# A change to a kernel

A Trainium2 kernel in Tile. Each change is traced through the code before it is run; then its result is given, and at the end why.

## The inputs

From the reference program:

~~~python
kernel_name = 'mk_vit_tower_d1_tok_img256_e98e00'
~~~

The reference program's inputs, by name, type and shape:

~~~text
x: float32 [4, 64, 512, 64]
L0_tok_W: float32 [256, 1152]
L0_attn_Wq: float32 [256, 256]
L0_attn_bq: float32 [256]
L0_attn_Wk: float32 [256, 256]
L0_attn_bk: float32 [256]
L0_attn_Wv: float32 [256, 256]
L0_attn_bv: float32 [256]
L0_attn_decay: float32 [256]
L0_attn_ln1_g: float32 [256]
L0_attn_ln1_b: float32 [256]
L0_attn_W1: float32 [1024, 256]
L0_attn_b1: float32 [1024]
L0_attn_W2: float32 [256, 1024]
L0_attn_b2: float32 [256]
L0_attn_ln2_g: float32 [256]
L0_attn_ln2_b: float32 [256]
L0_ffn_router_w: float32 [8, 256]
L0_ffn_w1: float32 [8, 256, 256]
L0_ffn_b1: float32 [8, 256]
L0_ffn_w2: float32 [8, 256, 256]
L0_ffn_b2: float32 [8, 256]
~~~

## The kernel

This version passes the check below.

~~~python
from contextlib import ExitStack
from itertools import zip_longest
import numpy as np
import concourse.bass as bass
import concourse.tile as tile
from concourse import mybir
from concourse.bass import ts
from concourse.masks import make_identity
from concourse._compat import with_exitstack
F32 = mybir.dt.float32
I32 = mybir.dt.int32
U16 = mybir.dt.uint16
AF = mybir.ActivationFunctionType
ALU = mybir.AluOpType
AX = mybir.AxisListType
P = 128
PATCH, STRIDE = 16, 8
NF = PATCH // 2 + 1
EPS = 1e-5
TERMS = list(range(NF)) + [NF + f for f in range(1, NF - 1)]
BQ, BK, BV, DEC, G1, B1, G2, B2, MB1, EB1 = 0, 2, 4, 6, 8, 10, 12, 14, 16, 24
@with_exitstack
def vit_tower_kernel(
    ctx: ExitStack,
    tc: tile.TileContext,
    x: bass.AP,
    coef: bass.AP,
    wtok: bass.AP,
    wqkv: bass.AP,
    vecs: bass.AP,
    w1: bass.AP,
    w2: bass.AP,
    mb2: bass.AP,
    rw: bass.AP,
    wex: bass.AP,
    route_c: bass.AP,
    out: bass.AP,
):
    nc = tc.nc
    B, NBLK, _, XW = x.shape
    D = wtok.shape[1]
    C = P // 2
    H = w1.shape[1]
    E = rw.shape[1]
    KD, KH = D // P, H // P
    J = STRIDE // 2
    TT = 4
    BLK = TT * P
    U = TT // 2
    NV = 8
    NQ = XW // (J * NV) // TT
    NT = len(TERMS)
    S = 2 * P
    NW = wex.shape[1]
    NB = B * NBLK
    NTOK = NB * BLK
    RW = D + 4
    FIRST, DIFF, SECOND, NUMBER = D, D + 1, D + 2, D + 3
    NS = NB - 1
    PERB = 2 * BLK // S
    FULL = [max(0, PERB * n - (E - 1)) for n in range(NS)]
    FULL.append(PERB * NS + E - 1)
    REG = NTOK + S
    SPARE = E - 1
    ROWS = E * REG + SPARE * S
    KMAX = FULL[NS] - FULL[NS - 1]
    const = ctx.enter_context(tc.tile_pool(name="const", bufs=1))
    early = ExitStack()
    emb = early.enter_context(tc.tile_pool(name="emb", bufs=1, side="right"))
    xpool = early.enter_context(tc.tile_pool(name="xp", bufs=1, side="right"))
    def load_x(i):
        xb = xpool.tile([P, XW], F32, name="xb")
        nc.sync.dma_start(out=xb, in_=x[i // NBLK, i % NBLK])
        return xb
    wu = emb.tile([P, 5, J, D], F32)
    with tc.tile_pool(name="prep", bufs=1) as prep:
        cf = prep.tile([P, 8, NT], F32)
        nc.sync.dma_start(out=cf, in_=coef)
        wf = prep.tile([P, NT, D], F32)
        wv = wtok.rearrange("(r c) d -> c r d", c=C)
        for h in range(2):
            rows = slice(h * C, (h + 1) * C)
            nc.sync.dma_start(out=wf[rows, 0:NF, :], in_=wv[:, 0:NF, :])
            nc.sync.dma_start(out=wf[rows, NF:NT, :], in_=wv[:, NF + 1 : 2 * NF - 1, :])
        xs = {0: load_x(0)}
        freq = list(range(NF)) + list(range(1, NF - 1))
        for odd in range(2):
            terms = [r for r in range(NT) if freq[r] % 2 == odd]
            for j in range(J):
                to = wu[:, 1 + odd, j, :]
                for r in terms:
                    if r == terms[0]:
                        nc.vector.tensor_scalar(to, wf[:, r, :], cf[:, j, r : r + 1], None, ALU.mult)
                    else:
                        nc.vector.scalar_tensor_tensor(to, wf[:, r, :], cf[:, j, r : r + 1], to, ALU.mult, ALU.add)
        nc.vector.scalar_tensor_tensor(wu[:, 3], wu[:, 1], 3.0, wu[:, 2], ALU.mult, ALU.subtract)
        nc.vector.tensor_tensor(wu[:, 0], wu[:, 1], wu[:, 2], ALU.add)
        nc.vector.tensor_tensor(wu[:, 4], wu[:, 1], wu[:, 2], ALU.subtract)
    vec = const.tile([P, vecs.shape[1]], F32)
    nc.sync.dma_start(out=vec, in_=vecs)
    wqkv_sb = const.tile([P, 3, KD, D], F32)
    nc.sync.dma_start(out=wqkv_sb, in_=wqkv.rearrange("w (k p) d -> p w k d", p=P))
    w1_sb = const.tile([P, KD, H], F32)
    nc.sync.dma_start(out=w1_sb, in_=w1.rearrange("(k p) h -> p k h", p=P))
    w2_sb = const.tile([P, KH, D], F32)
    nc.sync.dma_start(out=w2_sb, in_=w2.rearrange("(k p) d -> p k d", p=P))
    rw_sb = const.tile([P, KD, E], F32)
    nc.sync.dma_start(out=rw_sb, in_=rw.rearrange("(k p) e -> p k e", p=P))
    mb2_sb = const.tile([P, D], F32)
    nc.sync.dma_start(out=mb2_sb, in_=mb2.partition_broadcast(P))
    rc = const.tile([P, 2, P], F32)
    nc.sync.dma_start(out=rc, in_=route_c)
    ident = const.tile([P, P], F32)
    make_identity(nc, ident)
    mhalf = const.tile([P, 2, TT], F32)
    nc.gpsimd.memset(mhalf, -0.5)
    key0 = const.tile([P, TT, E], F32)
    for e in range(E):
        nc.gpsimd.memset(key0[:, :, e : e + 1], float(E - e))
    tile_f = const.tile([1, KMAX], F32)
    nc.gpsimd.iota(tile_f, pattern=[[1, KMAX]], base=0, channel_multiplier=0, allow_small_or_imprecise_dtypes=True)
    ones_e = const.tile([1, E], F32)
    nc.gpsimd.memset(ones_e, 1.0)
    euler = const.tile([P, TT], F32)
    nc.gpsimd.memset(euler, float(np.e))
    first = const.tile([P, E + 1], F32)
    for e in range(E + 1):
        nc.gpsimd.memset(first[:, e : e + 1], float(e * REG))
    cnt = const.tile([P, E], F32)
    nc.gpsimd.tensor_copy(cnt, first[:, :E])
    taken = const.tile([1, E], F32)
    nc.gpsimd.memset(taken, 0.0)
    none = const.tile([P, 2, RW], F32)
    nc.gpsimd.memset(none, 0.0)
    nc.gpsimd.iota(
        none[:, :, NUMBER : NUMBER + 1].bitcast(I32), pattern=[[1, 2]], base=NTOK, channel_multiplier=2
    )
    dram = ctx.enter_context(tc.tile_pool(name="dram", bufs=1, space=bass.MemoryType.DRAM))
    one = ctx.enter_context(tc.tile_pool(name="one", bufs=1))
    two = ctx.enter_context(tc.tile_pool(name="two", bufs=2))
    three = ctx.enter_context(tc.tile_pool(name="three", bufs=3))
    four = ctx.enter_context(tc.tile_pool(name="four", bufs=4))
    six = ctx.enter_context(tc.tile_pool(name="six", bufs=6))
    five = ctx.enter_context(tc.tile_pool(name="five", bufs=5))
    twelve = ctx.enter_context(tc.tile_pool(name="twelve", bufs=12))
    small = ctx.enter_context(tc.tile_pool(name="small", bufs=2))
    p_mm = ctx.enter_context(tc.tile_pool(name="p_mm", bufs=4, space=bass.MemoryType.PSUM))
    p_tm = ctx.enter_context(tc.tile_pool(name="p_tm", bufs=3, space=bass.MemoryType.PSUM))
    p_sm = ctx.enter_context(tc.tile_pool(name="p_sm", bufs=1, space=bass.MemoryType.PSUM))
    def fold(w, g, b, to):
        n, M = w.shape[1], w.shape[3] // P
        ps = p_sm.tile([P, n * M], F32, name="sm")
        for i in range(n):
            for m in range(M):
                for k in range(KD):
                    nc.tensor.matmul(
                        ps[:, i * M + m : i * M + m + 1],
                        lhsT=w[:, i, k, ts(m, P)],
                        rhs=vec[:, b + k : b + k + 1],
                        start=k == 0,
                        stop=k == KD - 1,
                    )
        nc.vector.tensor_tensor(vec[:, to : to + n * M], vec[:, to : to + n * M], ps, ALU.add)
        for k in range(KD):
            nc.scalar.mul(w[:, :, k, :], w[:, :, k, :], vec[:, g + k : g + k + 1])
    class Norm:
        def __init__(self):
            self.st = small.tile([P, TT, 6], F32, name="st")
            self.mv = small.tile([P, TT, 2], F32, name="mv")
        def stats(self, src, t):
            nc.vector.bn_stats(self.st[:, t, :], src[:, t, :])
            nc.vector.bn_aggr(self.mv[:, t, :], self.st[:, t, :])
        def factors_here(self):
            self.rstd = small.tile([P, 1, TT], F32, name="rstd1")
            y, var, t = self.rstd[:, 0, :], self.mv[:, :, 1], self.st[:, :, 0]
            bits = y.bitcast(I32)
            nc.vector.tensor_scalar(var, var, EPS, None, ALU.add)
            nc.vector.tensor_scalar(bits, var.bitcast(I32), 1, None, ALU.arith_shift_right)
            nc.vector.tensor_scalar(bits, bits, -1.0, float(0x5F375A00), ALU.mult, ALU.add)
            for _ in range(3):
                nc.vector.tensor_tensor(t, y, y, ALU.mult)
                nc.vector.scalar_tensor_tensor(t, t, -0.5, var, ALU.mult, ALU.mult)
                nc.vector.scalar_tensor_tensor(y, t, 1.5, y, ALU.add, ALU.mult)
        def factors(self, twice=False):
            n = 2 if twice else 1
            self.rstd = small.tile([P, n, TT], F32, name=f"rstd{n}")
            nc.gpsimd.tensor_scalar(self.rstd[:, 0, :], self.mv[:, :, 1], EPS, None, ALU.add)
            if twice:
                nc.gpsimd.tensor_scalar(
                    self.rstd[:, 1, :], self.mv[:, :, 1], 1.0 + EPS, EPS * EPS, ALU.mult, ALU.add
                )
            nc.gpsimd.tensor_tensor(self.rstd, self.rstd, mhalf[:, 0:n, :], ALU.pow)
        def apply(self, dst, src, i=0):
            for t in range(TT):
                nc.vector.tensor_scalar(
                    dst[:, t, :D],
                    src[:, t, :],
                    self.mv[:, t, 0:1],
                    self.rstd[:, i, t : t + 1],
                    ALU.subtract,
                    ALU.mult,
                )
    def to_features(dst, src):
        for k in range(KD):
            ps = p_mm.tile([P, BLK], F32, name="mm")
            for t in range(TT):
                nc.tensor.transpose(ps[:, ts(t, P)], src[:, t, ts(k, P)], ident)
            nc.scalar.copy(dst[:, k, :], ps)
    def halves(a):
        return [a.bitcast(U16)[:, :, i : 2 * D : 2] for i in (1, 0)]
    class Turn:
        def split(self, src):
            planes = one.tile([P, TT, 2 * D], U16, name="planes")
            for i, half in enumerate(halves(src)):
                nc.scalar.copy(planes[:, :, i * D : (i + 1) * D], half)
            self.start([planes.rearrange("p t d -> p (t d)")])
        def start(self, planes):
            self.turned = one.tile([P, TT, 2, KD, P], U16, name="turned")
            n = TT // len(planes)
            for j, plane in enumerate(planes):
                to = self.turned[:, j * n : (j + 1) * n]
                nc.sync.dma_start(out=to.rearrange("p t i k q -> p (t i k) q"), in_=plane, transpose=True)
        def join(self, dst, copy):
            for k in range(KD):
                to = dst[:, k, :].bitcast(U16).rearrange("p (t q i) -> p i t q", t=TT, i=2)
                for i in range(2):
                    copy(to[:, 1 - i], self.turned[:, :, i, k, :])
    def feature_mm(w, rhs, m):
        ps = p_mm.tile([P, BLK], F32, name="mm")
        for k in range(KD):
            nc.tensor.matmul(ps, lhsT=w[:, k, ts(m, P)], rhs=rhs[:, k, :], start=k == 0, stop=k == KD - 1)
        return ps
    def rows_of(i):
        return out[ts(i, BLK), :].rearrange("(q t) d -> q t d", q=P)
    carry = const.tile([P, KD], F32)
    class Block:
        def __init__(self, i):
            self.i = i
        def differences(self, xb):
            w = J * NV
            s0 = xb[:, : w * (NQ + 1)].rearrange("p (w n) -> p w n", n=NQ + 1)
            s1, s2, s3 = [
                xb[:, w * (NQ * r + 1) : w * (NQ * (r + 1) + 1)].rearrange("p (w n) -> p w n", n=NQ)
                for r in range(1, TT)
            ]
            self.xv = emb.tile([P, 5, w, NQ], F32, name="xv")
            v = [self.xv[:, i] for i in range(5)]
            def more(to, a, by, b):
                nc.vector.scalar_tensor_tensor(to, a, by, b, ALU.mult, ALU.add)
            def less(to, a, b):
                nc.vector.tensor_tensor(to, a, b, ALU.subtract)
            less(v[1], s3, s2)
            less(v[2], s2, s1)
            more(v[2], v[2], -2.0, v[1])
            more(v[1], s1, -2.0, v[1])
            less(v[3], s3, s1)
            less(v[0], s0[:, :, :NQ], s2)
            more(v[0], v[0], 2.0, v[3])
            less(v[4], s0[:, :, 1:], s2)
            more(v[4], v[3], -2.0, v[4])
        def embed(self):
            xv = self.xv.rearrange("p i (j w) n -> p i j (w n)", j=J)
            self.h = three.tile([P, TT, D], F32, name="h")
            h = [self.h[:, t, :] for t in range(TT)]
            def products(which):
                ps = p_tm.tile([P, 2, D], F32, name="tm")
                for n, i in enumerate(which):
                    for j in range(J):
                        nc.tensor.matmul(
                            ps[:, n, :], lhsT=xv[:, i, j, :], rhs=wu[:, i, j, :], start=j == 0, stop=j == J - 1
                        )
                return ps
            def scaled(to, a, by, b, op):
                nc.vector.scalar_tensor_tensor(to, a, by, b, ALU.mult, op)
            ab = emb.tile([P, 2, D], F32, name="ab")
            nc.scalar.copy(ab, products((1, 2)))
            a, b = ab[:, 0, :], ab[:, 1, :]
            p, q = h[0], h[3]
            scaled(p, b, 1.0 / 3, a, ALU.add)
            scaled(q, b, -1.0 / 3, a, ALU.add)
            yield
            ps = products((3, 0))
            c, m0 = ps[:, 0, :], ps[:, 1, :]
            norm = Norm()
            scaled(h[2], c, 2.0 / 3, p, ALU.subtract)
            scaled(h[1], c, 1.0 / 3, q, ALU.subtract)
            scaled(h[0], m0, 0.5, p, ALU.subtract)
            scaled(h[0], c, 1.0 / 6, h[0], ALU.add)
            scaled(h[3], c, 4.0 / 3, q, ALU.subtract)
            for t in range(TT - 1):
                norm.stats(self.h, t)
            yield
            nc.vector.tensor_tensor(h[3], products((4,))[:, 0, :], h[3], ALU.add)
            norm.stats(self.h, TT - 1)
            norm.factors(twice=True)
            yield
            self.z = one.tile([P, TT, D], F32, name="z")
            self.zz = one.tile([P, TT, D], F32, name="zz")
            norm.apply(self.zz, self.h, 1)
            norm.apply(self.z, self.h, 0)
        def split1(self):
            self.turn = Turn()
            self.turn.split(self.zz)
        def features1(self):
            self.hT = two.tile([P, KD, BLK], F32, name="hT")
            if self.i == 0:
                to_features(self.hT, self.zz)
                return
            self.turn.join(self.hT, nc.vector.tensor_copy)
        def retention(self, m):
            if m == 0:
                self.kv = one.tile([P, KD, BLK], F32, name="kv")
                self.ret = one.tile([P, KD, BLK], F32, name="ret")
            ks = two.tile([P, BLK], F32, name="ks")
            at = slice(m, m + 1)
            def tiles_order(a):
                return a.rearrange("p (r w) -> p w r", r=TT)
            def own_order(a):
                return a.rearrange("p (w r) -> p w r", r=TT)
            pk = feature_mm(wqkv_sb[:, 1], self.hT, m)
            nc.scalar.activation(own_order(ks), tiles_order(pk), AF.Identity, bias=vec[:, BK + m : BK + m + 1])
            pv = feature_mm(wqkv_sb[:, 2], self.hT, m)
            nc.vector.scalar_tensor_tensor(
                own_order(self.kv[:, m, :]),
                tiles_order(pv),
                vec[:, BV + m : BV + m + 1],
                own_order(ks),
                ALU.add,
                ALU.mult,
            )
            nc.vector.tensor_tensor_scan(
                ks,
                vec[:, DEC + m : DEC + m + 1].to_broadcast([P, BLK]),
                self.kv[:, m, :],
                0.0 if self.i % NBLK == 0 else carry[:, at],
                ALU.mult,
                ALU.add,
            )
            nc.vector.tensor_copy(carry[:, at], ks[:, BLK - 1 : BLK])
            pq = feature_mm(wqkv_sb[:, 0], self.hT, m)
            nc.vector.scalar_tensor_tensor(
                tiles_order(self.ret[:, m, :]),
                tiles_order(pq),
                vec[:, BQ + m : BQ + m + 1],
                own_order(ks),
                ALU.add,
                ALU.mult,
            )
        def residual(self):
            norm = Norm()
            for u in range(U):
                ps = p_tm.tile([P, 2, D], F32, name="tm")
                for i in range(2):
                    for k in range(KD):
                        nc.tensor.transpose(
                            ps[:, i, ts(k, P)], self.ret[:, k, ts(2 * u + i, P)], ident
                        )
                nc.vector.tensor_tensor(self.z[:, ts(u, 2), :], ps, self.z[:, ts(u, 2), :], ALU.add)
                for i in range(2):
                    norm.stats(self.z, 2 * u + i)
            norm.factors_here()
            self.zz = one.tile([P, TT, D], F32, name="zz")
            norm.apply(self.zz, self.z)
        def sum_up(self):
            nc.vector.tensor_tensor(self.h, self.h, self.z, ALU.add)
            nc.vector.tensor_tensor(self.h, self.h, mb2_sb.unsqueeze(1).to_broadcast([P, TT, D]), ALU.add)
        def split2(self):
            self.turn = Turn()
            self.turn.split(self.zz)
        def features2(self):
            self.hT = two.tile([P, KD, BLK], F32, name="hT")
            if self.i in (0, NS):
                to_features(self.hT, self.zz)
                return
            self.turn.join(self.hT, nc.scalar.copy)
        def mlp_in(self, m):
            if m == 0:
                self.aT = one.tile([P, KH, BLK], F32, name="aT")
            ps = feature_mm(w1_sb, self.hT, m)
            nc.scalar.activation(self.aT[:, m, :], ps, AF.Relu, bias=vec[:, MB1 + m : MB1 + m + 1])
        def mlp_out(self, u):
            if u == 0:
                self.norm = Norm()
            ps = p_tm.tile([P, 2, D], F32, name="tm")
            for i in range(2):
                for k in range(KH):
                    nc.tensor.matmul(
                        ps[:, i, :],
                        lhsT=self.aT[:, k, ts(u * 2 + i, P)],
                        rhs=w2_sb[:, k, :],
                        start=k == 0,
                        stop=k == KH - 1,
                    )
            nc.vector.tensor_tensor(self.h[:, ts(u, 2), :], ps, self.h[:, ts(u, 2), :], ALU.add)
            for i in range(2):
                self.norm.stats(self.h, u * 2 + i)
            if u == U - 1:
                self.norm.factors_here() if self.i >= NS - 1 else self.norm.factors()
                self.tok = one.tile([P, TT, D], F32, name="tok")
                self.norm.apply(self.tok, self.h)
                if self.i == NS:
                    nc.vector.tensor_tensor(self.h, self.h, self.tok, ALU.add)
                    return
                mean, rstd = self.norm.mv[:, :, 0], self.norm.rstd[:, 0, :]
                self.by = small.tile([P, 2, TT], F32, name="by")
                nc.vector.tensor_scalar(self.by[:, 0, :], rstd, 1.0, None, ALU.add)
                nc.vector.scalar_tensor_tensor(self.by[:, 1, :], mean, -1.0, rstd, ALU.mult, ALU.mult)
        def store(self):
            by = self.by
            for t in range(TT):
                nc.scalar.activation(
                    self.h[:, t, :],
                    self.h[:, t, :],
                    AF.Identity,
                    bias=by[:, 1, t : t + 1],
                    scale=by[:, 0, t : t + 1],
                )
            self.stored = nc.sync.dma_start(out=rows_of(self.i), in_=self.h)
            unordered("sums", self.stored, ())
        def rows(self):
            self.row = two.tile([P, TT, RW], I32, name="row")
            for i, half in enumerate(halves(self.tok)):
                nc.scalar.copy(self.row.bitcast(U16)[:, :, i * D : (i + 1) * D], half)
            nc.gpsimd.iota(
                self.row[:, :, NUMBER : NUMBER + 1],
                pattern=[[1, TT]],
                base=self.i * BLK,
                channel_multiplier=TT,
            )
        def turn3(self):
            self.turn = Turn()
            self.turn.start([self.row.bitcast(U16)[:, t, : 2 * D] for t in range(TT)])
        def join3(self):
            self.tokT = one.tile([P, KD, BLK], F32, name="tokT")
            self.turn.join(self.tokT, nc.vector.tensor_copy)
        def features3(self):
            self.tokT = one.tile([P, KD, BLK], F32, name="tokT")
            to_features(self.tokT, self.tok)
        def logits(self, t):
            if t == 0:
                self.lg = p_sm.tile([P, TT, E], F32, name="sm")
            for k in range(KD):
                nc.tensor.matmul(
                    self.lg[:, t, :],
                    lhsT=self.tokT[:, k, ts(t, P)],
                    rhs=rw_sb[:, k, :],
                    start=k == 0,
                    stop=k == KD - 1,
                )
        def choose(self):
            ps = self.lg
            shape = [P, TT, E]
            def wide(a):
                return a.unsqueeze(2).to_broadcast(shape)
            lg = small.tile(shape, F32, name="lg")
            top = small.tile([P, TT], F32, name="top")
            if self.i == NS:
                first_key = small.tile([P, TT], F32, name="first_key")
            else:
                first_key = self.row.bitcast(F32)[:, :, FIRST]
            nc.vector.tensor_copy(lg, ps)
            nc.vector.tensor_reduce(top, lg, AX.X, ALU.max)
            nc.vector.tensor_tensor(lg, lg, wide(top), ALU.subtract)
            key = small.tile(shape, F32, name="key")
            self.oh = oh = small.tile([P, 2, TT, E], F32, name="oh")
            nc.vector.scalar_tensor_tensor(key, lg, 0.0, key0, ALU.is_equal, ALU.mult)
            nc.vector.tensor_reduce(first_key, key, AX.X, ALU.max)
            nc.vector.tensor_tensor(oh[:, 0], key, wide(first_key), ALU.is_equal)
            nc.vector.scalar_tensor_tensor(lg, oh[:, 0], -3.0e38, lg, ALU.mult, ALU.add)
            second = small.tile([P, TT], F32, name="second")
            nc.vector.tensor_reduce(second, lg, AX.X, ALU.max)
            nc.vector.tensor_tensor(key, lg, wide(second), ALU.is_equal)
            nc.vector.tensor_tensor(key, key, key0, ALU.mult)
            nc.vector.tensor_reduce(top, key, AX.X, ALU.max)
            nc.vector.tensor_tensor(oh[:, 1], key, wide(top), ALU.is_equal)
            self.both = small.tile(shape, F32, name="both")
            nc.vector.tensor_tensor(self.both, oh[:, 0], oh[:, 1], ALU.add)
            self.ex = small.tile([P, TT], F32, name="ex")
            nc.gpsimd.tensor_tensor(self.ex, euler, second, ALU.pow)
        def weights(self, diff, second):
            share = small.tile([P, TT], F32, name="share")
            nc.vector.tensor_scalar(share, self.ex, 1.0, None, ALU.add)
            nc.vector.reciprocal(share, share)
            nc.vector.tensor_tensor(second, share, self.ex, ALU.mult)
            nc.vector.tensor_tensor(diff, share, second, ALU.subtract)
        def combine(self):
            diff = small.tile([P, TT], F32, name="diff")
            second = small.tile([P, TT], F32, name="second")
            self.weights(diff, second)
            shape = [P, TT, E]
            self.share = self.both
            nc.vector.tensor_tensor(self.share, self.both, second.unsqueeze(2).to_broadcast(shape), ALU.mult)
            first = self.oh[:, 0]
            nc.vector.tensor_tensor(first, first, diff.unsqueeze(2).to_broadcast(shape), ALU.mult)
            nc.vector.tensor_tensor(self.share, self.share, first, ALU.add)
        def place(self):
            oh = self.oh
            ps = p_sm.tile([P, 2, TT, E], F32, name="sm")
            for i in range(2):
                nc.tensor.matmul(ps[:, i], lhsT=rc[:, i, :], rhs=self.both, start=True, stop=True)
            before = small.tile([P, TT, E], F32, name="before")
            nc.vector.tensor_copy(before[:, 0, :], cnt)
            for t in range(TT):
                upto = cnt if t == TT - 1 else before[:, t + 1, :]
                nc.vector.tensor_tensor(upto, ps[:, 1, t, :], before[:, t, :], ALU.add)
            nc.vector.tensor_tensor(before, ps[:, 0], before, ALU.add)
            nc.vector.tensor_tensor(oh, oh, before.unsqueeze(1).to_broadcast([P, 2, TT, E]), ALU.mult)
            to = small.tile([P, 2, TT], I32, name="to")
            rowf = small.tile([P, 2, TT], F32, name="rowf")
            nc.vector.tensor_reduce(rowf, oh, AX.X, ALU.add)
            nc.vector.tensor_copy(to, rowf)
            self.weights(self.row.bitcast(F32)[:, :, DIFF], self.row.bitcast(F32)[:, :, SECOND])
            writes = []
            for t in range(TT):
                for c in range(2):
                    write = nc.gpsimd.indirect_dma_start(
                        out=xbuf,
                        out_offset=bass.IndirectOffsetOnAxis(ap=to[:, c, t : t + 1], axis=0),
                        in_=self.row[:, t, :],
                        in_offset=None,
                    )
                    unordered("rows", write, ())
                    writes.append(write)
            if self.i == 0:
                spare = xbuf[E * REG :, :].rearrange("(i p c) d -> p i (c d)", i=SPARE, p=P)
                zeros = none.rearrange("p c d -> p (c d)").unsqueeze(1).to_broadcast([P, SPARE, 2 * RW])
                write = nc.sync.dma_start(out=spare, in_=zeros.bitcast(I32))
                unordered("rows", write, ())
                writes.append(write)
                write = nc.sync.dma_start(
                    out=out[NTOK:, :].rearrange("(p c) d -> p c d", p=P), in_=none[:, :, :D]
                )
                unordered("sums", write, ())
            return writes
        def pads(self, writes):
            ends = small.tile([1, E], I32, name="ends")
            nc.vector.tensor_copy(ends, cnt[0:1, :])
            for e in range(E):
                end = nc.sync.value_load(ends[:, e : e + 1], min_val=e * REG, max_val=e * REG + NTOK)
                pad = xbuf[bass.ds(end, S), :].rearrange("(p c) d -> p c d", p=P)
                write = nc.sync.dma_start(out=pad, in_=none.bitcast(I32))
                unordered("rows", write, ())
                writes.append(write)
    def after(what, others):
        for other in others:
            tc.add_manual_dep(
                what.ins,
                other.ins.name,
                mybir.DependencyInfo(mybir.DependencyClass.Sync, mybir.DependencyReason.DATA),
                reason="rows",
            )
    def unordered(name, what, others):
        tc.declare_no_dep(what.ins, group=name, keep=[o.ins for o in others], reason="rows of their own")
        after(what, others)
        tc.add_to_no_dep_group(name, what.ins)
    xbuf = dram.tile([ROWS, RW], I32, name="xbuf")
    def take(n, block, writes):
        k = FULL[n] - FULL[n - 1]
        if not k:
            return
        full = small.tile([1, E], F32, name="full")
        nc.vector.tensor_tensor(full, cnt[0:1, :], first[0:1, :E], ALU.subtract)
        if n == NS:
            nc.vector.tensor_scalar(full, full, float(S - 1), None, ALU.add)
        whole = small.tile([1, E], I32, name="whole")
        nc.vector.tensor_copy(whole, full)
        nc.vector.tensor_scalar(whole, whole, S.bit_length() - 1, None, ALU.arith_shift_right)
        nc.vector.tensor_copy(full, whole)
        nc.vector.tensor_tensor(full, full, taken, ALU.subtract)
        upto = small.tile([1, E + 1], F32, name="upto")
        nc.vector.memset(upto[:, 0:1], 0.0)
        nc.vector.tensor_tensor_scan(upto[:, 1:], ones_e, full, 0.0, ALU.mult, ALU.add)
        base = small.tile([1, E + 1], F32, name="base")
        nc.vector.tensor_tensor(base[:, :E], taken, upto[:, :E], ALU.subtract)
        nc.vector.tensor_scalar(base[:, E:], upto[:, E:], -1.0, None, ALU.mult)
        nc.vector.scalar_tensor_tensor(base, base, float(S), first[0:1, :], ALU.mult, ALU.add)
        step = small.tile([1, E], F32, name="step")
        nc.vector.tensor_tensor(step, base[:, 1:], base[:, :E], ALU.subtract)
        shape = [1, k, E]
        past = small.tile([1, KMAX, E], F32, name="past")[:, :k, :]
        nc.vector.tensor_tensor(
            past,
            tile_f[:, :k].unsqueeze(2).to_broadcast(shape),
            upto[:, 1:].unsqueeze(1).to_broadcast(shape),
            ALU.is_ge,
        )
        table_f = small.tile([1, 2, KMAX], F32, name="table_f")[:, :, :k]
        nc.vector.tensor_reduce(table_f[:, 0, :], past, AX.X, ALU.add)
        nc.vector.tensor_tensor(past, past, step.unsqueeze(1).to_broadcast(shape), ALU.mult)
        nc.vector.tensor_reduce(table_f[:, 1, :], past, AX.X, ALU.add)
        nc.vector.scalar_tensor_tensor(
            table_f[:, 1, :], tile_f[:, :k], float(S), table_f[:, 1, :], ALU.mult, ALU.add
        )
        table = four.tile([1, 3, KMAX], I32, name="table")[:, :, :k]
        nc.vector.tensor_scalar(table[:, 0, :], table_f[:, 0, :], float(P), float((E - 1) * P), ALU.mult, ALU.min)
        nc.vector.tensor_scalar(table[:, 1, :], table_f[:, 1, :], base[:, 0:1], None, ALU.add)
        if block.i >= NS - 2:
            nc.vector.tensor_scalar(table[:, 2, :], table_f[:, 0, :], float(E - 1), None, ALU.min)
        if n < NS:
            nc.vector.tensor_scalar(upto, upto, float(k), None, ALU.min)
            nc.vector.tensor_tensor(taken, taken, upto[:, 1:], ALU.add)
            nc.vector.tensor_tensor(taken, taken, upto[:, :E], ALU.subtract)
        for t in range(k):
            tiles.append(Tile(table, t, block, writes if t == 0 else []))
    bank, loaded = [], []
    def load_bank():
        early.close()
        late = ctx.enter_context(tc.tile_pool(name="late", bufs=1, side="right"))
        bank.append(late.tile([P, E, NW], F32, name="bank"))
        for e in range(E):
            nc.scalar.dma_start(out=bank[0][:, e, :], in_=wex[ts(e, P), :])
            loaded.append(e)
            yield
    AHEAD = 4
    tiles = []
    added = []
    class Tile:
        def __init__(self, table, t, block, writes):
            self.table, self.t, self.block, self.writes = table, t, block, writes
        def load(self):
            t = self.t
            self.w = five.tile([P, NW], F32, name="w")
            if self.block.i < NS - 2:
                wrow = nc.sync.value_load(self.table[:, 0, t : t + 1], min_val=0, max_val=(E - 1) * P)
                nc.sync.dma_start(out=self.w, in_=wex[bass.ds(wrow, P), :])
            def rows():
                row = nc.sync.value_load(self.table[:, 1, t : t + 1], min_val=0, max_val=ROWS - S)
                return xbuf[bass.ds(row, S), :]
            self.xh = six.tile([P, 2 * KD, S], U16, name="xh")
            read = nc.sync.dma_start(out=self.xh, in_=rows().bitcast(U16)[:, : 2 * D], transpose=True)
            unordered("rows", read, self.writes)
            self.xg = twelve.tile([P, 2, RW - D], I32, name="xg")
            read = nc.sync.dma_start(out=self.xg, in_=rows()[:, D:].rearrange("(c p) d -> p c d", p=P))
            unordered("rows", read, self.writes)
        def fetch(self):
            if self.block.i >= NS - 2:
                assert len(loaded) == E
                t = self.t
                e = nc.vector.value_load(self.table[:, 2, t : t + 1], min_val=0, max_val=E - 1)
                nc.vector.tensor_copy(self.w.unsqueeze(1), bank[0][:, bass.ds(e, 1), :])
        def turn(self):
            self.xT = two.tile([P, KD, S], F32, name="xT")
            halves = self.xT.rearrange("p k s -> p (k s)").bitcast(U16).rearrange("p (k s i) -> p k s i", k=KD, i=2)
            for i in range(2):
                nc.scalar.copy(halves[:, :, :, 1 - i], self.xh[:, i * KD : (i + 1) * KD, :])
        def enter(self):
            self.ge = two.tile([P, KD, S], F32, name="ge")
            ps = p_mm.tile([P, KD, S], F32, name="mm")
            for m in range(KD):
                for k in range(KD):
                    nc.tensor.matmul(
                        ps[:, m, :],
                        lhsT=self.w[:, k * D + m * P : k * D + (m + 1) * P],
                        rhs=self.xT[:, k, :],
                        start=k == 0,
                        stop=k == KD - 1,
                    )
            for m in range(KD):
                nc.scalar.activation(
                    self.ge[:, m, :], ps[:, m, :], AF.Gelu, bias=self.w[:, 5 * D + m : 5 * D + m + 1]
                )
        def leave(self):
            w = self.w
            ps = p_tm.tile([P, 2, D], F32, name="tm")
            for c in range(2):
                for k in range(KD):
                    nc.tensor.matmul(
                        ps[:, c, :],
                        lhsT=self.ge[:, k, ts(c, P)],
                        rhs=w[:, (2 + k) * D : (3 + k) * D],
                        start=k == 0,
                        stop=k == KD - 1,
                    )
            share = small.tile([P, 2], F32, name="tile_share")
            tag = w[:, 5 * D + KD : 5 * D + KD + 1]
            nc.vector.scalar_tensor_tensor(
                share, self.xg.bitcast(F32)[:, :, FIRST - D], tag, self.xg.bitcast(F32)[:, :, DIFF - D], ALU.is_equal, ALU.mult
            )
            nc.vector.tensor_tensor(share, share, self.xg.bitcast(F32)[:, :, SECOND - D], ALU.add)
            y = four.tile([P, 2, D], F32, name="y")
            nc.vector.tensor_tensor(y, ps, w[:, 4 * D : 5 * D].unsqueeze(1).to_broadcast([P, 2, D]), ALU.add)
            for c in range(2):
                nc.vector.tensor_scalar(y[:, c, :], y[:, c, :], share[:, c : c + 1], None, ALU.mult)
            before = added[-2:] + [self.block.stored]
            for c in range(2):
                add = nc.gpsimd.indirect_dma_start(
                    out=out,
                    out_offset=bass.IndirectOffsetOnAxis(
                        ap=self.xg[:, c, NUMBER - D : NUMBER - D + 1], axis=0
                    ),
                    in_=y[:, c, :],
                    in_offset=None,
                    compute_op=ALU.add,
                )
                unordered("sums", add, before)
                added.append(add)
    class Expert:
        def __init__(self, e, block):
            self.e, self.block = e, block
        def load(self):
            self.w = bank[0][:, self.e, :]
        def fetch(self):
            pass
        def turn(self):
            pass
        def enter(self):
            self.ge = one.tile([P, KD, BLK], F32, name=("kv", "ret")[self.e % 2])
            for m in range(KD):
                ps = p_mm.tile([P, BLK], F32, name="mm")
                for k in range(KD):
                    nc.tensor.matmul(
                        ps,
                        lhsT=self.w[:, k * D + m * P : k * D + (m + 1) * P],
                        rhs=self.block.tokT[:, k, :],
                        start=k == 0,
                        stop=k == KD - 1,
                    )
                nc.scalar.activation(
                    self.ge[:, m, :], ps, AF.Gelu, bias=self.w[:, 5 * D + m : 5 * D + m + 1]
                )
        def leave(self):
            w, h = self.w, self.block.h
            for u in range(U):
                ps = p_tm.tile([P, 2, D], F32, name="tm")
                for i in range(2):
                    for k in range(KD):
                        nc.tensor.matmul(
                            ps[:, i, :],
                            lhsT=self.ge[:, k, ts(2 * u + i, P)],
                            rhs=w[:, (2 + k) * D : (3 + k) * D],
                            start=k == 0,
                            stop=k == KD - 1,
                        )
                y = one.tile([P, U, D], F32, name="zz")
                nc.vector.tensor_tensor(
                    y, ps, w[:, 4 * D : 5 * D].unsqueeze(1).to_broadcast([P, 2, D]), ALU.add
                )
                for i in range(2):
                    t = 2 * u + i
                    share = self.block.share[:, t, self.e : self.e + 1]
                    nc.vector.scalar_tensor_tensor(h[:, t, :], y[:, i, :], share, h[:, t, :], ALU.mult, ALU.add)
                if self.e == E - 1:
                    queue = nc.sync if u else nc.scalar
                    store = queue.dma_start(
                        out=rows_of(self.block.i)[:, ts(u, 2), :], in_=h[:, ts(u, 2), :]
                    )
                    unordered("sums", store, ())
    at = dict(load=0, fetch=0, turn=0, enter=0, leave=0)
    def advance(what, upto):
        while at[what] < min(upto, len(tiles)):
            getattr(tiles[at[what]], what)()
            at[what] += 1
    def expert_step(fetch=True):
        n = at["enter"]
        advance("load", n + AHEAD)
        advance("turn", n + 2)
        if fetch:
            advance("fetch", n + AHEAD)
        advance("enter", n + 1)
        advance("leave", n)
    blocks = [Block(i) for i in range(NB)]
    LEFT = 3
    def slot(known):
        if len(tiles) - at["enter"] > LEFT and at["enter"] + 2 <= known:
            expert_step()
    MANUAL = {
        mybir.EngineType.SP,
        mybir.EngineType.PE,
        mybir.EngineType.DVE,
        mybir.EngineType.Activation,
    }
    with tc.manual_schedule(engines=MANUAL):
        blocks[0].differences(xs.pop(0))
        xs[1] = load_x(1)
        for i in range(NS):
            new = blocks[i]
            known = len(tiles)
            mid = blocks[i - 1] if i >= 1 else None
            old = blocks[i - 2] if i >= 2 else None
            embed = new.embed()
            next(embed)
            if at["enter"] == 0:
                advance("turn", 2)
            if mid:
                mid.features2()
            if old:
                old.rows()
                old.turn3()
                old.store()
            next(embed)
            next(embed)
            if mid:
                mid.sum_up()
            next(embed, None)
            slot(known)
            if old:
                old.join3()
            if i == 0:
                fold(wqkv_sb, G1, B1, BQ)
            for m in range(KH):
                if mid:
                    mid.mlp_in(m)
                if m == 1 and i:
                    new.split1()
                if m == TT - 1:
                    slot(known)
                if m == KH - 3:
                    blocks[i + 1].differences(xs.pop(i + 1))
                    new.features1()
            if old:
                for t in range(TT):
                    old.logits(t)
            for m in range(KD):
                new.retention(m)
                if old and m == 0:
                    old.choose()
            if old:
                take(old.i + 1, old, old.place())
            if i + 2 < NB:
                xs[i + 2] = load_x(i + 2)
            slot(known)
            if mid:
                mid.mlp_out(0)
            new.residual()
            slot(known)
            if at["enter"] == 0:
                advance("load", 2)
            if i == 0:
                fold(w1_sb.unsqueeze(1), G2, B2, MB1)
            else:
                new.split2()
            if mid:
                mid.mlp_out(1)
        last, mid, old = blocks[NS], blocks[NS - 1], blocks[NS - 2]
        embed = last.embed()
        next(embed)
        mid.features2()
        old.rows()
        old.turn3()
        old.store()
        next(embed)
        next(embed)
        mid.sum_up()
        next(embed, None)
        expert_step()
        weights = load_bank()
        old.join3()
        for m in range(KH):
            mid.mlp_in(m)
            if m in (1, 2, 4, 5, 7):
                next(weights)
            if m == 1:
                last.split1()
            if m == TT - 1:
                expert_step()
            if m == KH - 3:
                last.features1()
        for t in range(TT):
            old.logits(t)
        next(weights)
        old.choose()
        expert_step()
        next(weights)
        mid.mlp_out(0)
        next(weights)
        take(NS - 1, old, old.place())
        expert_step(fetch=False)
        mid.mlp_out(1)
        last.retention(0)
        mid.features3()
        mid.rows()
        mid.store()
        last.retention(1)
        for t in range(TT):
            mid.logits(t)
        mid.choose()
        expert_step()
        writes = mid.place()
        last.residual()
        expert_step()
        expert_step()
        expert_step()
        mid.pads(writes)
        take(NS, mid, writes)
        last.features2()
        last.sum_up()
        for m in range(KH):
            last.mlp_in(m)
        expert_step()
        last.mlp_out(0)
        expert_step()
        last.mlp_out(1)
        rest = tiles[at["load"] :]
        del tiles[at["load"] :]
        for e in range(E):
            tiles.extend(rest[len(rest) * e // (E - 1) : len(rest) * (e + 1) // (E - 1)])
            tiles.append(Expert(e, last))
        expert_step()
        expert_step()
        last.features3()
        for t in range(TT):
            last.logits(t)
        last.choose()
        last.combine()
        while at["leave"] < len(tiles):
            expert_step()
def _dft():
    t = np.arange(PATCH)[:, None]
    f = np.arange(NF)[None, :]
    a = 2 * np.pi * ((t * f) % PATCH) / PATCH
    full = np.concatenate([np.cos(a), -np.sin(a)], axis=1) / np.sqrt(PATCH)
    full = full[:, TERMS].reshape(2, 2, 4, len(TERMS)).transpose(1, 0, 2, 3).reshape(2, 8, len(TERMS))
    return np.ascontiguousarray(np.repeat(full, 64, axis=0).astype(np.float32))
def _experts(w1, w2, b1, b2):
    E, D, _ = w1.shape
    parts = [w.reshape(E, -1, P, D).transpose(0, 2, 1, 3).reshape(E, P, -1) for w in (w1, w2)]
    tag = np.repeat(np.arange(E, 0, -1, dtype=np.float32)[:, None, None], P, axis=1)
    parts += [np.repeat(b2[:, None, :], P, axis=1), b1.reshape(E, -1, P).transpose(0, 2, 1), tag]
    return np.concatenate(parts, axis=2).reshape(E * P, -1)
def _segments(x):
    B, C, T, V = x.shape
    x = np.concatenate([x, np.repeat(x[:, :, -1:], STRIDE, axis=2)], axis=2)
    x = x.reshape(B, C, T // STRIDE + 1, 2, STRIDE // 2, V // 8, 8).transpose(0, 5, 3, 1, 4, 6, 2)
    parts = [x[..., r::4] for r in range(4)]
    parts = [p.reshape(B, V // 8, 2 * C, -1) for p in parts]
    return np.concatenate(parts, axis=3)
def kernel(**inputs):
    import concourse.bacc as bacc
    from concourse.bass_utils import run_bass_kernel_spmd
    a = {k.removeprefix("L0_"): np.asarray(v) for k, v in inputs.items()}
    def columns(v):
        return v.reshape(-1, P).T
    vecs = [
        columns(a[n])
        for n in (
            "attn_bq",
            "attn_bk",
            "attn_bv",
            "attn_decay",
            "attn_ln1_g",
            "attn_ln1_b",
            "attn_ln2_g",
            "attn_ln2_b",
            "attn_b1",
            "ffn_b1",
        )
    ]
    given = {
        "x": _segments(a["x"]),
        "coef": _dft(),
        "wtok": a["tok_W"].T,
        "wqkv": np.stack([a["attn_Wq"].T, a["attn_Wk"].T, a["attn_Wv"].T]),
        "vecs": np.concatenate(vecs, axis=1),
        "w1": a["attn_W1"].T,
        "w2": a["attn_W2"].T,
        "mb2": a["attn_b2"],
        "rw": a["ffn_router_w"].T,
        "wex": _experts(a["ffn_w1"], a["ffn_w2"], a["ffn_b1"], a["ffn_b2"]),
        "route_c": np.stack([np.triu(np.ones((P, P)), 1), np.ones((P, P))], axis=1).astype(np.float32),
    }
    B, C, T, V = a["x"].shape
    nc = bacc.Bacc("TRN2", target_bir_lowering=False, num_devices=1)
    arrays, args = {}, []
    for name, v in given.items():
        arrays[f"in_{name}"] = np.ascontiguousarray(v)
        args.append(nc.dram_tensor(f"in_{name}", v.shape, F32, kind="ExternalInput").ap())
    n, D = B * V * (T // STRIDE), a["tok_W"].shape[0]
    shape = (n + 256, D)
    args.append(nc.dram_tensor("out_0", shape, F32, kind="ExternalOutput").ap())
    with tile.TileContext(nc) as tc:
        vit_tower_kernel(tc, *args)
    r = run_bass_kernel_spmd(nc, [arrays], core_ids=[0])
    return np.asarray(r.results[0]["out_0"])[:n].reshape(B, -1, D)
~~~

## The check

Each version is built for the chip and then run in the instruction-level simulator with its race detector on. The run must end, and the outputs must be finite and agree with the reference within bounds. A version can fail by a data race, a semaphore race, a deadlock, NaN or inf, wrong values, a read of memory that it has not written, or a refusal by the build. The simulator fills memory that was never written with NaN and refuses most reads of bytes that still belong to an earlier tile. Tile gives a tile its slot at its first write; tiles of one tag take their slots in the order in which the code first writes them, while other ready work may be reordered; a deadlock over slots is found when the kernel is built. The race detector takes semaphore waits and drains, with what follows from them, as order. Queue order serves between TensorE's matmuls and transposes, except in the row-tile case below; on another engine it does not order a compute instruction's write after an earlier compute instruction's read, whatever the distance. It also counts as data races, when nothing orders them, two engines on one PSUM bank and 32-partition quadrant, reads included; two matmuls from different row tiles of one tiling mode into one bank and quadrant; and two Pool instructions in which different Q7 cores both read or both write the same 16 partitions, the cores being counted from each operand's start partition. A wait on an engine's compute instruction covers its earlier compute instructions. Most reads of SBUF or PSUM bytes last written under another tensor's name are refused, padding included.

## Change 1, to the kernel above

~~~diff
--- before.py
+++ after.py
@@ -303,7 +303,7 @@
             self.turn.split(self.zz)
         def features1(self):
             self.hT = two.tile([P, KD, BLK], F32, name="hT")
-            if self.i == 0:
+            if self.i in (0, NS):
                 to_features(self.hT, self.zz)
                 return
             self.turn.join(self.hT, nc.vector.tensor_copy)
@@ -378,11 +378,13 @@
                 self.aT = one.tile([P, KH, BLK], F32, name="aT")
             ps = feature_mm(w1_sb, self.hT, m)
             nc.scalar.activation(self.aT[:, m, :], ps, AF.Relu, bias=vec[:, MB1 + m : MB1 + m + 1])
-        def mlp_out(self, u):
+        def mlp_out(self, u, between=None):
             if u == 0:
                 self.norm = Norm()
             ps = p_tm.tile([P, 2, D], F32, name="tm")
             for i in range(2):
+                if i and between:
+                    between()
                 for k in range(KH):
                     nc.tensor.matmul(
                         ps[:, i, :],
@@ -636,8 +638,9 @@
             if self.block.i >= NS - 2:
                 assert len(loaded) == E
                 t = self.t
-                e = nc.vector.value_load(self.table[:, 2, t : t + 1], min_val=0, max_val=E - 1)
-                nc.vector.tensor_copy(self.w.unsqueeze(1), bank[0][:, bass.ds(e, 1), :])
+                engine, copy = ((nc.vector, nc.vector.tensor_copy), (nc.scalar, nc.scalar.copy))[t % 2]
+                e = engine.value_load(self.table[:, 2, t : t + 1], min_val=0, max_val=E - 1)
+                copy(self.w.unsqueeze(1), bank[0][:, bass.ds(e, 1), :])
         def turn(self):
             self.xT = two.tile([P, KD, S], F32, name="xT")
             halves = self.xT.rearrange("p k s -> p (k s)").bitcast(U16).rearrange("p (k s i) -> p k s i", k=KD, i=2)
@@ -661,7 +664,7 @@
                 )
         def leave(self):
             w = self.w
-            ps = p_tm.tile([P, 2, D], F32, name="tm")
+            self.ps = ps = p_tm.tile([P, 2, D], F32, name="tm")
             for c in range(2):
                 for k in range(KD):
                     nc.tensor.matmul(
@@ -671,6 +674,8 @@
                         start=k == 0,
                         stop=k == KD - 1,
                     )
+        def sums(self):
+            w, ps = self.w, self.ps
             share = small.tile([P, 2], F32, name="tile_share")
             tag = w[:, 5 * D + KD : 5 * D + KD + 1]
             nc.vector.scalar_tensor_tensor(
@@ -745,12 +750,14 @@
                         out=rows_of(self.block.i)[:, ts(u, 2), :], in_=h[:, ts(u, 2), :]
                     )
                     unordered("sums", store, ())
-    at = dict(load=0, fetch=0, turn=0, enter=0, leave=0)
+        def sums(self):
+            pass
+    at = dict(load=0, fetch=0, turn=0, enter=0, leave=0, sums=0)
     def advance(what, upto):
         while at[what] < min(upto, len(tiles)):
             getattr(tiles[at[what]], what)()
             at[what] += 1
-    def expert_step(fetch=True):
+    def expert_step(fetch=True, sums=True):
         n = at["enter"]
         advance("load", n + AHEAD)
         advance("turn", n + 2)
@@ -758,6 +765,8 @@
             advance("fetch", n + AHEAD)
         advance("enter", n + 1)
         advance("leave", n)
+        if sums:
+            advance("sums", n)
     blocks = [Block(i) for i in range(NB)]
     LEFT = 3
     def slot(known):
@@ -807,6 +816,8 @@
                 if m == KH - 3:
                     blocks[i + 1].differences(xs.pop(i + 1))
                     new.features1()
+            if i == NS - 1:
+                slot(known)
             if old:
                 for t in range(TT):
                     old.logits(t)
@@ -849,8 +860,6 @@
             mid.mlp_in(m)
             if m in (1, 2, 4, 5, 7):
                 next(weights)
-            if m == 1:
-                last.split1()
             if m == TT - 1:
                 expert_step()
             if m == KH - 3:
@@ -861,35 +870,38 @@
         old.choose()
         expert_step()
         next(weights)
+        last.retention(0)
+        writes = old.place()
         mid.mlp_out(0)
         next(weights)
-        take(NS - 1, old, old.place())
+        take(NS - 1, old, writes)
         expert_step(fetch=False)
         mid.mlp_out(1)
-        last.retention(0)
+        last.retention(1)
         mid.features3()
         mid.rows()
-        mid.store()
-        last.retention(1)
+        expert_step()
         for t in range(TT):
             mid.logits(t)
         mid.choose()
-        expert_step()
+        expert_step(sums=False)
         writes = mid.place()
+        mid.pads(writes)
         last.residual()
+        mid.store()
+        take(NS, mid, writes)
         expert_step()
         expert_step()
-        expert_step()
-        mid.pads(writes)
-        take(NS, mid, writes)
         last.features2()
         last.sum_up()
         for m in range(KH):
             last.mlp_in(m)
+            if m == TT - 1:
+                expert_step()
         expert_step()
-        last.mlp_out(0)
+        last.mlp_out(0, expert_step)
         expert_step()
-        last.mlp_out(1)
+        last.mlp_out(1, expert_step)
         rest = tiles[at["load"] :]
         del tiles[at["load"] :]
         for e in range(E):
@@ -902,7 +914,7 @@
             last.logits(t)
         last.choose()
         last.combine()
-        while at["leave"] < len(tiles):
+        while at["sums"] < len(tiles):
             expert_step()
 def _dft():
     t = np.arange(PATCH)[:, None]
~~~

### Trace

1. Diff in order.
   - `features1`: block `NS` now uses PE transposes into `p_mm` tag `mm`.
   - `mlp_out`: gains `between`, called between the two halves of its `tm` bank.
   - `Tile.fetch`: odd `t` copies the bank row on ScalarE, even `t` on VectorE. It writes tag `w` of pool `five`.
   - `leave` / `sums`: the VectorE work and the accumulating DMAs move to `sums`. `ps` (tag `tm`) and `w` are kept in `self`.
   - `at`, `advance`, `expert_step`: a `sums` counter, with a flag that skips it.
   - Main loop: an extra `slot(known)` at `i == NS - 1`.
   - Tail: `last.split1()` removed. `retention`, `place`, `pads`, `store`, `take` and the expert steps are moved, and one step has `sums=False`.
   - Final loop runs on `at["sums"]`.

2. `features1`. With `split1` gone for `last`, `to_features(self.hT, self.zz)` reads `zz` directly. `zz` is written by `norm.apply(self.zz, self.h, 1)` in the last embed stage, and `hT` is written whole by the copies. No `turned` is needed. Closed.

3. `between`. Does a `start=True` for half 1 after an expert step damage half 0? The `tm` tile is 2×256×4 = 2048 bytes, one bank. `start` clears the written-bits of the bank, not its data, and half 0 had reached its `stop`. The step's `leave` takes another of the 3 `tm` banks. Data is safe.

4. Bank fetch on ScalarE. `nc.scalar.copy` from SBUF to SBUF, fp32, with the index loaded on the same engine. The operands are legal. `table[:, 2, :]` is written when `block.i >= NS - 2`, as `fetch` requires.

5. Constants for counting. The bank needs `len(loaded) == E`, and the tail calls `next(weights)` 5+1+1+1 = 8 times, so E = 8. `PERB = 2*512/256 = 4`. FULL = 0, 0, 1, 5, 9, ..., then `FULL[NS] = 4*NS+7`. The last `take` makes 18 tiles and the usual one makes 4.

6. Does the extra `slot` fire? The loop by hand, with `LEFT = 3`:
   - i=4 starts with 1 tile and ends with 5; `enter+2 <= known` is 2 <= 1, so enter stays 0.
   - i=5, known 5: slots give enter 1, then 2. The new position would see 5-2 = 3 > 3, false. After `take` there are 9 tiles; enter goes to 3, then 4 (5 <= 5).
   - i=6, known 9: enter 5, 6, and the new position sees 3 again. After `take` there are 13; enter 7, then 8.
   
   So every later iteration ends with N tiles and enter = N-5, and the new slot does nothing. NS=5 also ends at N-5 (5 tiles, enter 0). A very small NS is excluded at least for NS=3, where the only tile of `take(NS - 1)` would be entered by `expert_step(fetch=False)` unfetched in the passing code.

7. Tail steps, with n = enter before each step:
   - after the embed: n=N-5, load and fetch to N-1;
   - m==3: n=N-4, load and fetch to N;
   - after `old.choose()`: n=N-3;
   - `take(NS - 1)` gives length N+4; `fetch=False` step: n=N-2, sums to N-2;
   - after `mid.rows()`: n=N-1, fetch to N+3, sums to N-1;
   - `sums=False`: n=N, fetch to N+4, enter to N+1, leave to N, sums stays N-1;
   - `take(NS)` gives length N+22; next step: n=N+1, fetch to N+5, leave to N+1, sums to N+1.
   
   The counters are ends of ranges, so tile index N-1 has been left but not summed when that last step starts.

8. How long is `w` held? `sums` reads `w[:, 5 * D + KD : ...]` as the tag and `w[:, 4 * D : 5 * D]` as the bias. Hence a `w` slot is released only after `sums`. In a usual step n, the live tiles are n-1, n, n+1, n+2 and the fetch (or load) adds n+3: exactly 5, the size of `five`. There is no spare.

9. The step after `sums=False`, n=N+1. Live `w`:
   - index N-1, DMA-loaded, waiting for its `sums`;
   - indices N, N+1, N+2, N+3, fetched from the bank and not yet summed (N is not even left).
   
   All 5 slots are taken. `advance("fetch", n + AHEAD)` now runs `fetch` for index N+4. Its `load` wrote no `w`, as `block.i = NS-1`, so this copy is the first write and needs a sixth slot.

10. Which engine waits? Index N+4 is the first tile of `take(NS, ...)`, so t = 0 and `[t % 2]` picks `nc.vector`. The slot it needs can come only from index N-1, as later tiles are released later. That release depends on `sums` of N-1: its `scalar_tensor_tensor` and its `nc.vector.tensor_tensor(y, ps, w[...])`, both VectorE.

11. Can VectorE run those first? `expert_step` issues fetch before sums, and DVE is in `MANUAL` of `tc.manual_schedule`, so its order is the code's. Between the `sums=False` step and this fetch VectorE has only `place`, `pads`, `residual` and `take` work, none of which is that `sums`. The fetch waits for a slot freed by later instructions of its own queue: a cycle. Had t been odd, the copy would sit on ScalarE and VectorE could pass it; parity here gives VectorE.

12. Could the `tm` slots trouble it too? Tile N-1's `ps` is held over `last.residual()`, which takes two more, and `leave` of N needs one. Residual banks are freed by VectorE adds ahead of this point, or N-1's by `sums`, so that alone makes no cycle.

13. Remaining moves. `mid.store()` comes before the first `sums` of a tile of `mid`, so `self.block.stored` exists. `mid.pads(writes)` precedes `take(NS, mid, writes)`, so the reads of its first tile (`t == 0`) keep the pad writes in their list. `old.place()` before `mlp_out(0)` leaves `writes` in hand for `take(NS - 1, old, writes)`. All close.

14. Weighing. The numerics and memory accesses hold; the `w` cycle is certain on every schedule that keeps VectorE's order, and is met at build. Forecast: a deadlock over the slots of tag `w` in pool `five`, at the bank fetch of the first tile of the last `take`.

Verdict before the run: it deadlocks (chance of passing: 7 in 100).

### Result

The version deadlocked.

~~~text
DeadlockException: Deadlock detected!
Tile w_19061 (needed by I-19096, InstTensorCopy from kernel.py::643) is waiting for a slot of tag 'w' (without tag= or offset=, a tile's tag is its name) of pool 'five' (bufs=5); all of that tag's slots are held by w_18280, w_18551, w_18574, w_18701, w_18813.
Tile xh_19528 (needed by I-19538, InstDmaTransposeAnt from kernel.py::632) is waiting for a slot of tag 'xh' (without tag= or offset=, a tile's tag is its name) of pool 'six' (bufs=6); all of that tag's slots are held by xh_19062, xh_19137, xh_19231, xh_19309, xh_19382, xh_19457.
If the tiles on a line above must be live at the same time, raise bufs= for their tag or give some of them another tag.
  line 982, in kernel: with tile.TileContext(nc) as tc:
~~~

## Trying a fix

Steps 8 to 11 found this fault. `w_19061` is index N+4, whose VectorE copy `I-19096` needs a sixth slot of `five` (bufs=5); `w_18280`, first of the five holders, is likely the unsummed index N-1. The waiting `xh_19528` is likely the SP queue stopped downstream. A repair must issue that `sums` before this fetch.

~~~diff
--- before.py
+++ after.py
@@ -891,4 +891,5 @@
         mid.store()
         take(NS, mid, writes)
+        advance("sums", at["leave"])
         expert_step()
         expert_step()
~~~

The held-over `sums` still follows `mid.place()`, but now precedes the fetch of N+4 on VectorE, so N-1 gives its slot back and N to N+4 fill the five. `residual` takes the two other `tm` banks before it, and VectorE frees them. Its block was stored long before. The six `xh` slots turn over once ScalarE proceeds. Left is a fault in the reordered tail or the ScalarE fetches that the deadlock hid. Chance of passing: 86 in 100.

The patched version passed the check.

The run confirms that summing the held-over tile before the next fetch ends the deadlock; the patched version was not run on a chip. The patch cures the fault and keeps the delay past `mid.place()`, giving up only its stretch beyond that fetch. "A repair must issue that `sums` before this fetch" is too strong: a sixth slot, if it fits in SBUF, would also break the cycle. The ScalarE fetches were not tested alone.

## Why change 1 failed

A slot goes back only after the last reader of its tile. A first write that needs the slot must not stand ahead of that reader in a queue which `manual_schedule` keeps in code order. The rule comes from the code and the message. Before the change, the bias and tag were read in `leave`, which no step skipped, so no step needed more than five slots: a usual one began with four live `w` tiles, and its load or fetch took the fifth slot.

On a chip. The build stops while the instructions are being ordered, so no program exists and nothing reaches a chip.

The trace in hindsight. The forecast was right, and by the real cause. Steps 8 to 11 decided it, and they hold on a recount of the counters, as do the 18 tiles of the last `take`.

The message settles the tag, the pool, its five holders and a tensor copy at the line of the fetch; that the copy is on VectorE follows from t = 0. The `xh` line was not foreseen. It is likely a consequence: ScalarE stops at the odd fetch of N+5, which stands before the `turn` of N+4, so that tile and the five after it keep their `xh` slots.

The patched version keeps the lines of steps 3 and 13 and passes, as it does with the `tm` state of step 12, since it sums N-1 only after `last.residual()`. The case of an odd t in step 11 was not run.

To carry over. When the last reader of a tile is split off and one call skips it, count the tag's live tiles at the next first write. Then see whether the release stands behind that write on the same in-order engine, or waits on another in-order engine for work that stands behind it.
